# A change to a kernel

A Trainium2 kernel in raw Bass. Each change is traced through the code before it is run; then its result is given, and at the end why.

## The inputs

From the reference program:

~~~python
kernel_name = 'mk_flamingo_gated_d2_seqx_r4_b9a48d'
~~~

The reference program's inputs, by name, type and shape:

~~~text
x: float32 [16, 112, 256]
ctx_1024: float32 [16, 375, 256]
g_xattn: float32 [2]
g_ffn: float32 [2]
L0_xattn_Wq: float32 [16, 256, 16]
L0_xattn_bq: float32 [16, 16]
L0_xattn_Wk: float32 [16, 256, 16]
L0_xattn_bk: float32 [16, 16]
L0_xattn_Wv: float32 [16, 256, 16]
L0_xattn_bv: float32 [16, 16]
L0_xattn_Wo: float32 [256, 256]
L0_xattn_bo: float32 [256]
L0_ffn_router_w: float32 [256, 14]
L0_ffn_rms_w: float32 [14, 256]
L0_ffn_w1: float32 [14, 256, 512]
L0_ffn_w2: float32 [14, 512, 256]
L0_ffn_rms_w_s: float32 [2, 256]
L0_ffn_w1_s: float32 [2, 256, 512]
L0_ffn_w2_s: float32 [2, 512, 256]
L1_xattn_Wq: float32 [256, 256]
L1_xattn_bq: float32 [256]
L1_xattn_Wk: float32 [256, 256]
L1_xattn_bk: float32 [256]
L1_xattn_Wv: float32 [256, 256]
L1_xattn_bv: float32 [256]
L1_xattn_Wo: float32 [256, 256]
L1_xattn_bo: float32 [256]
L1_ffn_router_w: float32 [4, 256]
L1_ffn_rn_g: float32 [256]
L1_ffn_rn_b: float32 [256]
L1_ffn_w1: float32 [4, 256, 512]
L1_ffn_ln_g: float32 [4, 512]
L1_ffn_ln_b: float32 [4, 512]
L1_ffn_w2: float32 [4, 512, 256]
L1_ffn_on_g: float32 [256]
L1_ffn_on_b: float32 [256]
~~~

## The kernel

This version passes the check below. Parts that the changes do not touch are left out, as marked.

~~~python
from contextlib import ExitStack
import concourse.bass as bass
from concourse import mybir
ALU = mybir.AluOpType
ACT = mybir.ActivationFunctionType
AX = mybir.AxisListType.X
F32 = mybir.dt.float32
BF16 = mybir.dt.bfloat16
U32 = mybir.dt.uint32
P = 128
B, T, D = 16, 112, 256
S, SC, C = 375, 3, 125
# ... lines 13 to 15 left out
GB = 4
# ... lines 17 to 20 left out
E0, E0S, E1 = 14, 2, 4
QW = 2 * T
LN_EPS = 1e-5
# ... lines 24 to 29 stand in the diff
    engine.wait_ge(sem, value)
def three_products(nc, out, left, right, first=True, last=True):
# ... lines 32 to 37 left out
class Core:
    def __init__(self, nc, ctx):
# ... lines 40 to 50 stand in the diff
        self.tg_f = self.sb("tg_f", [P, 2], F32)
        self.mv = self.sb("mv", [T, B, 2], F32)
        self.rstd = self.sb("rstd", [T, B], F32)
        self.gate = self.sb("gate", [T, 2, B], F32)
        self.pos = self.sb("pos", [T, 2, B], mybir.dt.int32)
        self.rstd2 = self.sb("rstd2", [T, B], F32)
        self.ps = ctx.enter_context(nc.psum_tensor("ps", [P, 8, 512], F32))
    def sb(self, name, shape, dt, ctx=None):
        return (ctx or self.ctx).enter_context(self.nc.sbuf_tensor(name, shape, dt))
    def sem(self, name):
# ... lines 61 to 69 stand in the diff
        self.b, self.half, self.odd = b, half, odd
def turn(b):
    return Turn(b, b // 2, b % 2)
class Ring(Turn):
    def __init__(self, quarter, slot):
        super().__init__(4 * quarter + slot, 2 * quarter + slot // 2, slot % 2)
# ... lines 76 to 82 stand in the diff
        JJ = P // (2 * DH)
# ... lines 84 to 105 left out
        oT = sb("oT", [P, T], F32)
        rden = sb("rden", [T, 2, QH], F32)
# ... lines 108 to 113 stand in the diff
        psMX = k.ps[:, 4:6, :]
# ... lines 115 to 121 left out
        FILL = -(-NBLK // B)
# ... lines 123 to 128 left out
        first_q = [sem(f"qfirst{q}") for q in ("sp", "pool")]
# ... lines 130 to 135 left out
        rows = lambda g: slice(GB * g, GB * (g + 1))
# ... lines 137 to 140 left out
        one_set, ones_in, v_ones, passed, zero_set = sem("oneset"), sem("onesin"), sem("vones"), sem("passed"), sem("zeroset")
        ctx_in = [sem(f"ctxin{i}") for i in range(2)]
        a_full, a_hi, a_lo, y_full, y_used, y_st, y_var, act_q = (
            sem(s) for s in ("afull", "ahi", "alo", "yfull", "yused", "yst", "yvar", "actq"))
        k_sp, k_pool = ([sem(f"kin{q}{i}") for i in range(4)] for q in ("sp", "pool"))
# ... lines 146 to 166 left out
        def run(eng, emit):
# ... lines 168 to 170 left out
            with eng.Fori(0, 2) as i:
                for u in range(3, 7):
                    at = lambda r: Ring(i + (u + r) // 4, (u + r) % 4)
                    emit(at(-1), at(0), at(1), (at(3),), (at(4),), (at(5),))
            for b in range(11, B + 1):
                at = lambda r: ring(b + r) if b + r < B else None
# ... lines 177 to 194 left out
        def stack_queries(eng, batches, pieces, stacked):
# ... lines 196 to 202 stand in the diff
                    if not isinstance(l.b, int) or l.b >= 2:
                        sp.wait_ge(ctx_lo, l.b - 1)
                    sp.sem_inc(passed, 1)
                    sp.dma_start(ctxF[:, l.odd], a["ctxT"][bass.ds(l.b, 1)].rearrange("b (t p) s -> p (b t) s", p=P))\
# ... lines 207 to 239 left out
                def tokens(g):
                    sp.dma_start(k.xs[:, rows(g), :], a["x"][rows(g)].rearrange("b t d -> t b d")).then_inc(x_in[g], 16)
# ... lines 242 to 429 left out
            def _(act):
# ... lines 431 to 505 left out
                nc.scalar.activation(raw[:, 3], raw[:, 3], ACT.Copy, scale=k.tg_x[:, 0:1]).then_inc(wo_scaled, 1)
# ... lines 507 to 509 left out
                nc.scalar.activation(bo_b[:], bo_b[:], ACT.Copy, scale=k.tg_x[:T, 0:1]).then_inc(bo_scaled, 1)
# ... lines 511 to 515 left out
                def fill(b):
                    blocks = slice(FILL * b.b, min(FILL * (b.b + 1), NBLK)) if isinstance(b.b, int) else bass.ds(b.b * FILL, FILL)
                    count = blocks.stop - blocks.start if isinstance(b.b, int) else FILL
                    if count <= 0:
                        return
                    act.dma_start(xd.rearrange("(n p) d -> p n d", p=P)[:, blocks, :],
                                  zero[:].unsqueeze(1).broadcast_to([P, count, D])).then_inc(k.filled, 16)
                def emit(p, b, n, ws, x, l):
                    if b is not None and isinstance(b.b, int) and b.b == 0:
                        act.wait_ge(w_lo, 4)
                        act.wait_ge(zero_set, 1)
                    for s in range(NJ):
                        row, g = values_at(p, b, s)
                        if row is not None and s % 2 == 1:
                            act.wait_ge(pv_full, row.b * NH + g + 1)
                            at_least(act, o_full, row.b * NH + g)
                            nc.scalar.activation(oT[:], psPV, ACT.Copy).then_inc(o_copied, 1)
                        of, j = scores_at(p, b, s)
                        if of is not None:
                            act.wait_ge(st_full, of.b * NJ + j + 1)
                            at_least(act, pv_full, of.b * NH + j // 2 - 1)
                            nc.scalar.activation(Pf[:, j % PB], psST[:C, j % 2, :, 0:SC * T], ACT.Exp, scale=DH ** -0.5).then_inc(exp_done, 1)
# ... lines 538 to 547 left out
                        if b is not None and s == 6:
                            fill(b)
# ... lines 550 to 557 stand in the diff
                    pool.wait_ge(ctx_hi, row.b + 1)
                    nc.gpsimd.tensor_tensor(ctxL[:, row.odd], ctxF[:, row.odd], ctxH[:, row.odd], ALU.subtract).then_inc(ctx_lo, 1)
# ... lines 560 to 566 left out
                def emit(p, b, n, ws, x, l):
# ... lines 568 to 578 left out
                    elif b is not None and 8 <= b.b < 8 + NG:
# ... lines 580 to 582 left out
                        for r in range(GB * (b.b - 8), GB * (b.b - 7)):
                            nc.gpsimd.tensor_tensor(k.xs[:, r, :], k.xs[:, r, :], bo_b[:], ALU.add).then_inc(offset_done, 1)
# ... lines 585 to 588 left out
                pool.wait_ge(id_zero, 1)
                nc.gpsimd.affine_select(out=k.ident[:], in_=k.ident[:], compare_op=ALU.not_equal, fill=1.0,
# ... lines 591 to 596 stand in the diff
                low(1)
# ... lines 598 to 608 left out
                pool.wait_ge(k.filled, 16 * -(-NBLK // FILL))
                pool.wait_ge(offset_done, B)
            @block.vector
            def _(dve):
# ... lines 613 to 619 left out
                def normed(g):
                    dve.wait_ge(root_done, g + 1)
                    nc.vector.reciprocal(k.rstd[:, rows(g)], root[:, rows(g)]).then_inc(rstd_done, 1)
# ... lines 623 to 672 left out
                def finish(b, g):
# ... lines 674 to 676 left out
                    nc.vector.tensor_tensor(
                        attn[:, bass.ds(b.b, 1), g * QH * DH:(g + 1) * QH * DH].rearrange("p o (h d) -> p (o h) d", d=DH),
                        psO[:, :, 0:DH], rden[:, g % 2, :].unsqueeze(2).broadcast_to([T, QH, DH]), ALU.mult).then_inc(o_free, 1)
                def rows_low(g, t):
                    dve.wait_ge(a_hi, KD * g + t + 1)
                    nc.vector.scalar_tensor_tensor(aT[1][:, g % 2, t, :], psA(g, t), bias[:, 2, t:t + 1], aT[0][:, g % 2, t, :],
                                                   ALU.add, ALU.subtract).then_inc(a_lo, 1)
                def add_rows(n):
                    dve.wait_ge(y_full, n + 1)
                    nc.vector.tensor_tensor(k.xs[:, n, :], psY(n), k.xs[:, n, :], ALU.add).then_inc(y_used, 1)
                def row_moments(n):
                    dve.wait_ge(y_used, n + 1)
                    nc.vector.bn_stats(stats[:, n, :], k.xs[:, n, :]).then_inc(y_st, 1)
                def emit(p, b, n, ws, x, l):
# ... lines 691 to 693 left out
                    for s in range(NJ):
# ... lines 695 to 710 left out
                        if b is None and p is not None and s == 3:
# ... lines 712 to 717 stand in the diff
                for t in range(KD):
# ... lines 719 to 725 left out
                for r in range(B):
                    dve.wait_ge(y_st, r + 1)
                    nc.vector.bn_aggr(k.mv[:, r, :], stats[:, r, :]).then_inc(y_var, 1)
                dve.wait_ge(y_var, B)
def linker(engine, sem):
    count = [0]
    def link(ins):
        count[0] += 1
        ins.then_inc(sem, 1)
        engine.wait_ge(sem, count[0])
# ... lines 736 to 745 left out
def route(nc, k, name, router_dram, E, gate, eps, factor, ctx, rms=None, affine=None):
    EP = max(E, 8)
    sb = lambda n_, shape, dt: k.sb(f"{name}_r_{n_}", shape, dt, ctx)
    sem = lambda n_: k.sem(f"{name}_r_{n_}")
# ... lines 750 to 752 left out
    iota_i, iota = sb("iotai", [T, EP], mybir.dt.int32), sb("iota", [T, EP], F32)
# ... lines 754 to 756 left out
    ones = sb("ones", [P, T], F32)
    sums = sb("sums", [T, 2 * E], F32)
    r_in, iota_done, parts_done, sums_full, full, exp_ready, exp_done, step = (
# ... lines 760 to 766 stand in the diff
        @block.gpsimd
        def _(pool):
            nc.gpsimd.iota(iota_i[:], pattern=[[1, EP]], base=0, channel_multiplier=0).then_inc(iota_done, 1)
        @block.tensor
        def _(pe):
            pe.wait_ge(parts_done, 1)
            if affine:
                for t in range(KD):
                    last = nc.tensor.matmul(k.ps[:T, 1, 0:2 * E], ones[:], rt[:, t, :], start=t == 0, stop=t == KD - 1)
# ... lines 776 to 786 left out
        def _(dve):
            link = linker(dve, step)
            tt, ts = nc.vector.tensor_tensor, nc.vector.tensor_scalar
            dve.wait_ge(r_in, 16)
            dve.wait_ge(iota_done, 1)
            link(nc.vector.tensor_copy(iota[:], iota_i[:]))
            if affine:
                scale, offset, rstd = affine
# ... lines 795 to 864 left out
        self.scale = E0 + e if shared else e
# ... lines 866 to 872 left out
        self.block = u - 2 * SH if self.shared is None else None
# ... lines 874 to 877 left out
def l0_experts(nc, k, a, xd, yd, filled, ahead):
    with ExitStack() as ctx:
        sb = lambda name, shape, dt: k.sb("f0_" + name, shape, dt, ctx)
        sem = lambda name: k.sem("f0_" + name)
        E = E0
# ... lines 883 to 888 left out
        xg = sb("xg", [P, 3, D], F32)
# ... lines 890 to 892 left out
        yo = sb("yo", [P, 3, D], F32)
# ... lines 894 to 899 left out
        iota = sb("iota", [T, 2 * E + NBLK], F32)
# ... lines 901 to 905 left out
        top, gate = sb("top", [T, 2, B], F32), k.gate
        red, red2 = sb("red", [T, B], F32), sb("red2", [T, B], F32)
        cnt, nblk, incl, base = (sb(n_, [T, E], F32) for n_ in ("cnt", "nblk", "incl", "base"))
        cmp = yo[:T].rearrange("p i d -> p (i d)")
        ones_e = sb("ones", [T, E], F32)
        posf, pos = sb("posf", [T, 2, B], F32), k.pos
# ... lines 912 to 917 left out
        xg_in = [sem(f"xgin{i}") for i in range(3)]
        y_st = [sem(f"yst{i}") for i in range(3)]
        (rw_in, r_in, made, tri_done, w1_hi, w1_lo, w2_hi, w2_lo, eps_set, root_done, step, xn_dve,
         xn_act, x_full, x_hi, x_lo, rp_done, logits_done, exp_ready, exp_done, mb_done, rank_done, pos_done, bexp_done,
         scattered, t_full, t_hi, t_lo, up_full, act_done, h_hi, h_lo, y_full, y_out, ys_used, rms_done, ms_done, norm_done) = (
            sem(s) for s in ("rwin", "rin", "made", "tri", "w1hi", "w1lo", "w2hi", "w2lo", "epsset", "root",
# ... lines 924 to 953 left out
        def shared_before(u):
# ... lines 955 to 961 stand in the diff
                sp.dma_start(rw[:, E0:, :], a["F0_rms_w_s"]).then_inc(rw_in, 16)
# ... lines 963 to 976 left out
                for b in range(NBLK + XG_AHEAD):
                    if b < NBLK:
                        if b >= 3:
                            sp.wait_ge(t_full, b - 2)
                        sp.dma_start(xg[:, b % 3, :], xd[b * P:(b + 1) * P, :]).then_inc(xg_in[b % 3], 16)
                    d = b - XG_AHEAD
                    if d >= 0:
                        sp.wait_ge(y_out, d + 1)
                        sp.dma_start(yd[d * P:(d + 1) * P, :], yo[:, d % 3, :]).then_inc(y_st[d % 3], 16)
                for i in range(3):
                    sp.wait_ge(y_st[i], 16 * len(range(i, NBLK, 3)))
            @block.gpsimd
            def _(pool):
                nc.gpsimd.iota(iota_i[:, 0:E], pattern=[[-1, E]], base=E, channel_multiplier=0).then_inc(made, 1)
                nc.gpsimd.iota(iota_i[:, E:2 * E], pattern=[[P, E]], base=0, channel_multiplier=0).then_inc(made, 1)
                nc.gpsimd.iota(iota_i[:, 2 * E:], pattern=[[1, NBLK]], base=0, channel_multiplier=0).then_inc(made, 1)
                nc.gpsimd.memset(tri[:], 1.0).then_inc(tri_done, 1)
                pool.wait_ge(tri_done, 1)
                nc.gpsimd.affine_select(out=tri[:], in_=tri[:], compare_op=ALU.is_gt, fill=0.0, base=0,
                                        pattern=[[1, T]], channel_multiplier=-1).then_inc(tri_done, 1)
# ... lines 997 to 1035 left out
            def _(pe):
# ... lines 1037 to 1085 left out
                def up(s):
                    pe.wait_ge(w1_lo, s.shared + 1)
                    weights = lambda i, t, m: w1[i][:, SLOTS_S[s.shared], t, m * P:(m + 1) * P]
                    at = 2 * s.part * T
# ... lines 1090 to 1143 left out
            def _(act):
# ... lines 1145 to 1149 left out
                for b in range(0, B, GB):
                    nc.scalar.activation(k.xn[:, b, :], k.xs[:, b, :], ACT.Identity, bias=nmean[:, b:b + 1],
                                         scale=sc[:, b:b + 1]).then_inc(xn_act, 1)
# ... lines 1153 to 1214 left out
            def _(dve):
                link = linker(dve, step)
                tt, ts, stt = nc.vector.tensor_tensor, nc.vector.tensor_scalar, nc.vector.scalar_tensor_tensor
# ... lines 1218 to 1293 left out
                def place():
# ... lines 1295 to 1302 left out
                    at = cmp[:, E * E:E * E + 2 * B * E].rearrange("p (i b e) -> p i b e", i=2, b=B)
# ... lines 1304 to 1328 left out
                def add_shared(s):
                    dve.wait_ge(y_full, s.u + 1)
                    for q in range(2):
                        b = 2 * s.part + q
                        at_least(dve, ys_used, B * s.shared)
                        stt(k.xs[:, b, :], k.ps[:T, 4 + s.odd, q * D:(q + 1) * D], k.tg_f[:T, 0:1], k.xs[:, b, :],
                            ALU.mult, ALU.add).then_inc(ys_used, 1)
# ... lines 1336 to 1338 left out
                for s in range(-2, UNITS):
# ... lines 1340 to 1356 left out
                    if 0 <= s < len(LOADS) - FIRST_LOADS:
                        l = LOADS[FIRST_LOADS + s]
                        split1(l)
                        if LOW_POOL <= l.n < len(LOADS) - 1:
# ... lines 1361 to 1369 stand in the diff
        self.w1 = [sb(f"w1{p}", [P, E1, KD, HID], BF16) for p in ("hi", "lo")]
        self.w2 = [sb(f"w2{p}", [P, E1, HM, D], BF16) for p in ("hi", "lo")]
        self.ln = sb("ln", [P, 2, E1, HM], F32)
        self.on = sb("on", [T, 2, D], F32)
        self.offset = sb("offset", [T, E1], F32)
        self.logits = sb("logits", [T, B, E1], F32)
        self.gate = sb("gate", [T, 2, B], F32)
        self.pos = sb("pos", [T, 2, B], mybir.dt.int32)
        self.bexp = sb("bexp", [1, 2, NB1], mybir.dt.int32)
        self.trib = sb("trib", [T, 2, T], BF16)
        self.order, self.ones = sb("order", [T, E1], F32), sb("ones", [T, E1], F32)
        self.iota = sb("iota", [T, MOST + NB1], F32)
# ... lines 1382 to 1384 left out
        self.at = sb("at", [T, 2, HB, E1], F32)
# ... lines 1386 to 1389 left out
        self.nblk, self.incl, self.base = (sb(n, [T, E1], F32) for n in ("nblk", "incl", "base"))
# ... lines 1391 to 1416 left out
def gates(nc, f, link):
    ts = nc.vector.tensor_scalar
# ... lines 1419 to 1422 left out
    link(nc.vector.scalar_tensor_tensor(f.total[:], f.total[:], L1_GATE_EPS, f.sum[:], ALU.mult, ALU.add))
    link(ts(f.total[:], f.total[:], 1.0, None, ALU.add))
    link(nc.vector.reciprocal(f.gate[:, 0, :], f.total[:]))
    return nc.vector.tensor_tensor(f.gate[:, 1, :], f.gate[:, 0, :], f.sum[:], ALU.mult)
def bases(nc, f, link, h):
    tt, ts = nc.vector.tensor_tensor, nc.vector.tensor_scalar
    link(tt(f.grid[:], f.rank[:, HB, :].unsqueeze(2).broadcast_to([T, E1, MOST]),
            f.iota[:, 0:MOST].unsqueeze(1).broadcast_to([T, E1, MOST]), ALU.is_gt))
# ... lines 1431 to 1437 stand in the diff
    for i in range(2):
        link(tt(f.at[:, i], f.pick[:, h, i], f.tmp[:], ALU.mult))
    link(nc.vector.reduce_sum(f.posf[:], f.at[:], AX))
    return nc.vector.tensor_copy(f.pos[:, :, f.half(h)], f.posf[:])
def block_experts(nc, f, link, h):
    link(nc.vector.tensor_tensor(f.of[:], f.iota[0:1, MOST:].unsqueeze(2).broadcast_to([1, NB1, E1]),
                                 f.incl[0:1].unsqueeze(1).broadcast_to([1, NB1, E1]), ALU.is_ge))
    link(nc.vector.reduce_sum(f.bexf[:], f.of[:], AX))
    return nc.vector.tensor_scalar(f.bexp[:, h, :], f.bexf[:], float(E1 - 1), None, ALU.min)
# ... lines 1447 to 1449 left out
        last = nc.tensor.matmul(rank[:, d:, :], f.trib[:, 1, :], f.Mb[:, 0:HB + 1 - d, :], start=False, stop=d == HB)
    return last
def l1_attention(nc, k, a, yd, xd, f1, ahead):
    with ExitStack() as ctx:
        sb = lambda name, shape, dt: k.sb("a1_" + name, shape, dt, ctx)
        sem = lambda name: k.sem("a1_" + name)
# ... lines 1456 to 1468 left out
        yg = sb("yg", [T, 2, B, D], F32)
# ... lines 1470 to 1489 left out
        ones = sb("ones", [P, T], F32)
# ... lines 1491 to 1493 left out
        r_in, vec_in, rt_done, rp_done, off_full, off_done, w_hi, w_lo, log_full, log_done, on_done = (
# ... lines 1495 to 1500 stand in the diff
        SPLIT_FROM, LOW_FROM = 3, 4
# ... lines 1502 to 1505 left out
        yg_in = [sem(f"ygin{b}") for b in range(B)]
# ... lines 1507 to 1523 left out
        cols = lambda p: slice(2 * p * T, 2 * (p + 1) * T)
# ... lines 1525 to 1531 stand in the diff
                    if b >= CT:
# ... lines 1533 to 1553 left out
            def _(pool):
                def gather(b):
                    for i in range(2):
                        nc.gpsimd.indirect_dma_start(
                            out=yg[:, i, b, :], out_offset=None, in_=yd,
                            in_offset=bass.IndirectOffsetOnAxis(k.pos[:, i, b:b + 1], 0),
                            bounds_check=NBLK * P - 1, oob_is_err=True).then_inc(yg_in[b], 16)
                def scatter(i, b):
                    nc.gpsimd.indirect_dma_start(
                        out=xd, out_offset=bass.IndirectOffsetOnAxis(f1.pos[:, i, b:b + 1], 0),
                        in_=k.xn[:, b, :], in_offset=None, bounds_check=NBLK * P - 1, oob_is_err=True).then_inc(k.dispatched, 16)
# ... lines 1565 to 1575 left out
                rows = [(i, b) for b in range(HB) for i in range(2)]
                for i in range(FIRST, LAST):
# ... lines 1578 to 1590 left out
                    if batch(b):
# ... lines 1592 to 1594 left out
                        nc.gpsimd.tensor_tensor(k.xs[:, b, :], k.xs[:, b, :], cb[:], ALU.add).then_inc(cb_done, 1)
                        if b:
                            low_context(b)
# ... lines 1598 to 1603 stand in the diff
                                                pattern=[[1, T]], channel_multiplier=-1).then_inc(tri_done, 1)
                    if i == AGAIN:
# ... lines 1606 to 1608 left out
                    if i in SCATTERS:
                        if i == SCATTER:
                            pool.wait_ge(pos_done, 1)
                        for _ in range(SCATTERS[i]):
                            scatter(*rows.pop(0))
# ... lines 1614 to 1746 left out
            def _(act):
                def normed(b, rstd, nm, ready, done):
                    act.wait_ge(ready, b // 2 + 1)
                    nc.scalar.activation(k.xn[:, b, :], k.xs[:, b, :], ACT.Identity, bias=nm[:, b:b + 1],
                                         scale=rstd[:, b:b + 1]).then_inc(done, 1)
# ... lines 1752 to 1820 left out
            def _(dve):
                tt, ts, stt = nc.vector.tensor_tensor, nc.vector.tensor_scalar, nc.vector.scalar_tensor_tensor
# ... lines 1823 to 1876 left out
                for i in range(FIRST, LAST):
# ... lines 1878 to 1919 left out
                    if batch(i + 1):
# ... lines 1921 to 1926 left out
                        stt(k.xs[:, b, :], k.ps[:T, Y2, :D], k.tg_x[:T, 1:2], k.xs[:, b, :], ALU.mult, ALU.add).then_inc(y2_used, 1)
# ... lines 1928 to 1941 left out
                    if batch(i - 1):
# ... lines 1943 to 1946 left out
                        stt(k.xs[:, b, :], k.ps[:T, Y1, :D], rden[:, b:b + 1], k.xs[:, b, :], ALU.mult, ALU.add).then_inc(y1_used, 1)
# ... lines 1948 to 1951 left out
                        if b % 2 == 1:
                            p = b // 2
                            dve.wait_ge(var3_done, b + 1)
                            ts(v3[:, two(p)], mv3[:, two(p), 1], LN_EPS, None, ALU.add).then_inc(v3_ready, 1)
# ... lines 1956 to 1958 left out
                        x_low((i - 4) // 2, X3, xt3_hi, xt3_lo)
# ... lines 1960 to 1966 stand in the diff
                        nc.vector.memset(f1.trib[:, 1, :], 1.0).then_inc(made, 1)
                        nc.vector.memset(f1.Mb[:, HB, :], 0.0).then_inc(made, 1)
# ... lines 1969 to 1974 stand in the diff
                        block_experts(nc, f1, link, 0).then_inc(pos_done, 1)
                    if i == 8:
                        dve.wait_ge(vec_in, 64)
                        ts(f1.on[:], f1.on[:], k.tg_f[:T, 1:2], None, ALU.mult).then_inc(on_done, 1)
# ... lines 1979 to 1992 stand in the diff
        warm = sb("warm", [P, 1], F32)
        z = sb("z", [P, 2, HID], F32)
# ... lines 1995 to 2001 stand in the diff
        xg_in, y_st = [sem(f"xgin{i}") for i in range(RING)], [sem(f"yst{i}") for i in range(3)]
        yg_in = [sem(f"ygin{b}") for b in range(B)]
        (eps_set, x_full, x_hi, x_lo, up_full, st_done, var_done, std_done, rstd_done, shift_done, z_done, t_full, relu_done,
         r_hi, r_lo, y_full, y_out, exp_ready, exp_done, mb_done, rank_done, rank_read, pos_done, bexp_done, step,
         gates_done, beta_done, first_done, sum_done, fst_done, fvar_done, fstd_done, frstd_done, scale_done, x_done, stored, warmed) = (
            sem(s) for s in ("epsset", "xfull", "xhi", "xlo", "upfull", "st", "var", "std", "rstd", "shift", "z", "tfull",
                             "relu", "rhi", "rlo", "yfull", "yout", "expready", "exp", "mb", "rankdone", "rankread", "pos",
                             "bexp", "step", "gates", "beta", "first", "sum", "fst", "fvar", "fstd", "frstd", "scale",
# ... lines 2010 to 2023 stand in the diff
                    sp.wait_ge(x_done, j + 1)
                    sp.dma_start(a["out"][j], k.xs[:, j, :]).then_inc(stored, 16)
                late = list(range(B))
                for b in range(BLOCKS + AHEAD):
                    if b < BLOCKS:
                        if b % NB1 == 0:
# ... lines 2030 to 2042 stand in the diff
            @block.tensor
            def _(pe):
                expert = {}
                def expert_of(s):
                    return pe.value_load(f1.bexp[0:1, s // NB1, s % NB1:s % NB1 + 1], min_val=0, max_val=E1 - 1)
                def turned(g):
                    pe.wait_ge(xg_in[g % RING], 16 * (g // RING + 1))
# ... lines 2050 to 2094 left out
            def _(act):
                act.wait_ge(eps_set, 1)
                def x_high(g):
                    act.wait_ge(x_full, g + 1)
                    at_least(act, up_full, g - 1)
                    nc.scalar.activation(xgT[0][:, g % 2], k.ps[:, 6 + g % 2, 0:KD * P].rearrange("p (t n) -> p t n", t=KD),
                                         ACT.Copy).then_inc(x_hi, 1)
# ... lines 2102 to 2105 left out
                def relu(t, e, chunks):
                    for i in chunks:
                        nc.scalar.activation(rf[:, t % 2, i, :], k.ps[:, 2 + t % 2, i * P:(i + 1) * P], ACT.Relu,
                                             bias=ln[:, 1, bass.ds(e, 1), i], scale=ln[:, 0, bass.ds(e, 1), i]).then_inc(relu_done, 1)
                def normed(s):
                    act.wait_ge(shift_done, s + 1)
                    at_least(act, t_full, s - 1)
                    nc.scalar.activation(z[:, s % 2, :], k.ps[:, s % 2, :], ACT.Identity, bias=shift[:, s % 2:s % 2 + 1],
                                         scale=rstd[:, s % 2:s % 2 + 1]).then_inc(z_done, 1)
# ... lines 2115 to 2122 stand in the diff
                act.wait_ge(exp_ready, 1)
                nc.scalar.activation(f1.EX[:], f1.L[:], ACT.Exp).then_inc(exp_done, 1)
                nc.scalar.activation(warm[:], eps[:, 0:1], ACT.Sqrt).then_inc(warmed, 1)
                for n in STEPS:
                    g, s, t = (block_at(n + d) for d in (2, 0, -1))
                    if t is not None:
                        if t == NB1:
                            act.wait_ge(bexp_done, 1)
                        e = act.value_load(f1.bexp[0:1, t // NB1, t % NB1:t % NB1 + 1], min_val=0, max_val=E1 - 1)
# ... lines 2132 to 2146 left out
                for j in range(HB, B + 1):
                    if j < B:
                        first(j)
                    if j > HB:
# ... lines 2151 to 2172 stand in the diff
                for n in STEPS:
                    t = block_at(n - 1)
                    if t is not None:
# ... lines 2176 to 2196 stand in the diff
                tt, ts, stt = nc.vector.tensor_tensor, nc.vector.tensor_scalar, nc.vector.scalar_tensor_tensor
                nc.vector.memset(eps[:], LN_EPS).then_inc(eps_set, 1)
                def x_low(g):
# ... lines 2200 to 2205 stand in the diff
                    at_least(dve, std_done, s - 1)
# ... lines 2207 to 2212 left out
                    stt(shift[:, s % 2:s % 2 + 1], mv[:, s % 2, 0:1], -1.0, rstd[:, s % 2:s % 2 + 1],
                        ALU.mult, ALU.mult).then_inc(shift_done, 1)
                def high(t):
                    dve.wait_ge(relu_done, HM * t + HM)
                    at_least(dve, y_full, t - 1)
# ... lines 2218 to 2230 stand in the diff
                    nc.vector.bn_aggr(fmv[:, j, :], fstats[:, j, :]).then_inc(fvar_done, 1)
                def finish(j):
                    dve.wait_ge(fvar_done, j + 1)
                    stt(acc[:, j, :], acc[:, j, :], fmv[:, j, 0:1], on[:, 0, :], ALU.subtract, ALU.mult).then_inc(scale_done, 1)
# ... lines 2235 to 2239 left out
                    stt(k.xs[:, j, :], acc[:, j, :], frstd[:, j:j + 1], k.xs[:, j, :], ALU.mult, ALU.add).then_inc(x_done, 1)
# ... lines 2241 to 2244 left out
                for n in STEPS:
                    g, s, t, m = (block_at(n + d) for d in (2, 0, -1, -2))
# ... lines 2247 to 2253 left out
                    if m is not None:
# ... lines 2255 to 2260 stand in the diff
                        dve.wait_ge(gates_done, 1)
# ... lines 2262 to 2270 left out
                for j in range(HB, B + 1):
                    if j < B:
                        combine(j)
                    if j > HB:
# ... lines 2275 to 2281 stand in the diff
            sp.wait_ge(stored, 16)
def build(nc, a, out, stages=4):
    a = dict(a, out=out)
    with ExitStack() as ctx:
# ... lines 2286 to 2292 stand in the diff
            l0_experts(nc, k, a, xd, yd, k.filled, ahead)
            k.release()
        if stages >= 3:
            ahead.features(k, ctx, "a1_cT")
            f1 = Ready(nc, k, ctx)
# ... lines 2298 to 2305 stand in the diff
    import numpy as np
# ... lines 2307 to 2342 left out
~~~

## The check

Each version is built for the chip and then run in the instruction-level simulator with its race detector on. The run must end, and the outputs must be finite and agree with the reference within bounds. A version can fail by a data race, a semaphore race, a deadlock, NaN or inf, wrong values, a read of memory that it has not written, or a refusal by the build. The simulator fills memory that was never written with NaN and refuses most reads of bytes that still belong to an earlier tile.

## Change 1, to the kernel above

~~~diff
--- before.py
+++ after.py
@@ -24,6 +24,10 @@
 RMS_EPS = 1.1920929e-07
 L0_GATE_EPS, L1_GATE_EPS = 1e-9, 1e-8
 NBLK = (2 * N - E0 - (2 * N - E0) % P) // P + E0
+HB = B // 2
+NB1 = (2 * HB * T - E1 - (2 * HB * T - E1) % P) // P + E1
+MOST = -(-HB * T // P)
+SPARE = 2 * HB * T
 def at_least(engine, sem, value):
     if isinstance(value, int) and value <= 0:
         return
@@ -40,11 +44,13 @@
         self.nc, self.ctx = nc, ctx
         self.sems = []
         self.xs = self.sb("xs", [T, B, D], F32)
-        self.xn = self.sb("xn", [T, B, D], F32)
+        self.xn_wide = self.sb("xn", [T, B, D + 2], F32)
+        self.xn = self.xn_wide[:, :, 0:D]
         self.xT = [self.sb(f"xT_{p}", [P, KD, N], BF16) for p in ("hi", "lo")]
         self.ident = self.sb("ident", [P, P], F32)
         self.filled = nc.alloc_semaphore(name="filled")
         self.dispatched = nc.alloc_semaphore(name="dispatched")
+        self.rows_filled = nc.alloc_semaphore(name="rows_filled")
         self.g_x = self.sb("g_x", [P, 2], F32)
         self.g_f = self.sb("g_f", [P, 2], F32)
         self.tg_x = self.sb("tg_x", [P, 2], F32)
@@ -61,9 +67,8 @@
         self.sems.append(self.nc.alloc_semaphore(name=name))
         return self.sems[-1]
     def release(self):
-        self.nc.all_engine_barrier()
         self.nc.clear_and_free_semaphores(self.sems)
-        self.nc.all_engine_barrier()
+        self.nc.all_engine_barrier(sem_only=True)
         self.sems = []
 class Turn:
     def __init__(self, b, half, odd):
@@ -76,7 +81,7 @@
         self.quarter, self.slot = quarter, slot
 def ring(b):
     return Ring(b // 4, b % 4)
-def l0_attention(nc, k, a, xd):
+def l0_attention(nc, k, a, xd, xw):
     with ExitStack() as ctx:
         sb = lambda name, shape, dt: k.sb("a0_" + name, shape, dt, ctx)
         sem = lambda name: k.sem("a0_" + name)
@@ -108,6 +113,8 @@
         attn = k.xn
         aT = [sb(f"aT_{p}", [P, 2, KD, GT], BF16) for p in ("hi", "lo")]
         zero = sb("zero", [P, D], F32)
+        spare_i, spare = sb("sparei", [P, NB1], mybir.dt.int32), sb("spare", [P, NB1, 2], F32)
+        spare_made, spare_set = k.sem("a0_sparemade"), k.sem("a0_spareset")
         ONES = 200
         one = sb("one", [4 * KD * JJ * S // ONES, ONES], BF16)
         psST = k.ps[:, 0:4, :].rearrange("p (u h) n -> p u h n", u=2)
@@ -196,7 +203,7 @@
             for jj, h, i, part in pieces:
                 eng.dma_start(stkQ[SIDE * h + DH * i:SIDE * h + DH * (i + 1), jj, batches],
                               QS[2 * DH * jj + DH * h:2 * DH * jj + DH * (h + 1), part, batches]).then_inc(stacked, 16)
-        with nc.Block() as block:
+        with nc.Block(no_gpsimd_drain=True) as block:
             @block.sync
             def _(sp):
                 def load(l):
@@ -550,8 +557,13 @@
                         for row in x[0:1] if s == 1 else x[1:] if s == 4 else ():
                             cast(row)
                 run(act, emit)
+                act.wait_ge(spare_set, 1)
+                blank_rows = xw.rearrange("(n p) d -> p n d", p=P)
+                act.dma_start(blank_rows[:, :, 0:D], zero[:].unsqueeze(1).broadcast_to([P, NB1, D])).then_inc(k.rows_filled, 16)
+                act.dma_start(blank_rows[:, :, D:], spare[:]).then_inc(k.rows_filled, 16)
                 for t in range(KD):
                     rows_high(LAST, t)
+                act.wait_ge(k.rows_filled, 32)
             @block.gpsimd
             def _(pool):
                 def low_context(row):
@@ -591,6 +603,7 @@
                                         base=0, pattern=[[-1, P]], channel_multiplier=1).then_inc(id_done, 1)
                 nc.gpsimd.memset(V[:], 0.0).then_inc(v_zero, 1)
                 nc.gpsimd.memset(zero[:], 0.0).then_inc(zero_set, 1)
+                nc.gpsimd.iota(spare_i[:], pattern=[[P, NB1]], base=SPARE, channel_multiplier=1).then_inc(spare_made, 1)
                 pool.wait_ge(v_zero, 1)
                 nc.gpsimd.memset(V[:, :, :, :, DH], 1.0).then_inc(v_ones, 1)
                 low(0)
@@ -712,6 +725,8 @@
                             for r in range(3):
                                 row_moments(r)
                 run(dve, emit)
+                dve.wait_ge(spare_made, 1)
+                nc.vector.tensor_copy(spare[:], spare_i[:].unsqueeze(2).broadcast_to([P, NB1, 2])).then_inc(spare_set, 1)
                 done = 3
                 for r in range(done, done + 4):
                     row_moments(r)
@@ -760,7 +775,7 @@
         sem(s) for s in ("in", "iota", "parts", "sumsfull", "full", "expready", "exp", "step"))
     over = lambda ap: ap.unsqueeze(2).broadcast_to([T, B, EP])
     logits = k.ps[:T, 0, 0:B * E].rearrange("p (b e) -> p b e", e=E)
-    with nc.Block() as block:
+    with nc.Block(no_gpsimd_drain=True) as block:
         @block.sync
         def _(sp):
             sp.dma_start(raw[:], router_dram).then_inc(r_in, 16)
@@ -955,7 +970,7 @@
             return min(max(0, u), 2 * SH)
         def blocks_before(u):
             return max(0, u - 2 * SH)
-        with nc.Block() as block:
+        with nc.Block(no_gpsimd_drain=True) as block:
             @block.sync
             def _(sp):
                 sp.dma_start(rw[:, 0:E0, :], a["F0_rms_w"]).then_inc(rw_in, 16)
@@ -1361,9 +1376,6 @@
                             split2(l)
                         if l.n == len(LOADS) - 1:
                             last2(l)
-HB = B // 2
-NB1 = (2 * HB * T - E1 - (2 * HB * T - E1) % P) // P + E1
-MOST = -(-HB * T // P)
 class Ready:
     def __init__(self, nc, k, ctx):
         sb = lambda name, shape, dt: k.sb("f1_" + name, shape, dt, ctx)
@@ -1431,7 +1443,7 @@
     link(nc.vector.reduce_sum(f.nblk[:], f.grid[:], AX))
     link(nc.vector.tensor_tensor_scan(f.incl[:], f.ones[:], f.nblk[:], 0.0, ALU.mult, ALU.add))
     link(tt(f.base[:], f.incl[:], f.nblk[:], ALU.subtract))
-    link(ts(f.base[:], f.base[:], float(P), float(h * NB1 * P), ALU.mult, ALU.add))
+    link(ts(f.base[:], f.base[:], float(P), None, ALU.mult))
 def places(nc, f, link, h):
     tt = nc.vector.tensor_tensor
     link(tt(f.tmp[:], f.rank[:, 0:HB, :], f.over_b(f.base[:]), ALU.add))
@@ -1495,6 +1507,7 @@
             sem(s) for s in ("rin", "vecin", "rtdone", "rpdone", "offfull", "offdone", "whi", "wlo", "logfull", "logdone", "ondone"))
         tri = sb("tri", [T, T], F32)
         iota_i = sb("iotai", [T, MOST + NB1], mybir.dt.int32)
+        row_i = sb("rowi", [T, HB], mybir.dt.int32)
         rank = k.ps[:T, Y2, 288:288 + (HB + 1) * E1].rearrange("p (b e) -> p b e", e=E1)
         (tri_done, iota_done, made, d_step, mb_done, rank_done, rank_read, pos_done) = (
             sem(s) for s in ("tri", "iota", "made", "dstep", "mb", "rank", "rankread", "pos"))
@@ -1525,7 +1538,7 @@
         two = lambda p: slice(2 * p, 2 * p + 2)
         in_pair = lambda b: slice((b % 2) * T, (b % 2 + 1) * T)
         ps_pair = lambda bank: k.ps[:, bank, 0:KD * 2 * T].rearrange("p (t q) -> p t q", t=KD)
-        with nc.Block() as block:
+        with nc.Block(no_gpsimd_drain=True) as block:
             @block.sync
             def _(sp):
                 def load(b):
@@ -1598,6 +1611,7 @@
                     if i == 1:
                         nc.gpsimd.iota(iota_i[:, 0:MOST], pattern=[[P, MOST]], base=0, channel_multiplier=0).then_inc(iota_done, 1)
                         nc.gpsimd.iota(iota_i[:, MOST:], pattern=[[1, NB1]], base=0, channel_multiplier=0).then_inc(iota_done, 1)
+                        nc.gpsimd.iota(row_i[:], pattern=[[2 * T, HB]], base=0, channel_multiplier=2).then_inc(iota_done, 1)
                         nc.gpsimd.memset(tri[:], 1.0).then_inc(tri_done, 1)
                         pool.wait_ge(tri_done, 1)
                         nc.gpsimd.affine_select(out=tri[:], in_=tri[:], compare_op=ALU.is_gt, fill=0.0, base=0,
@@ -1960,7 +1974,7 @@
                     if i == 2:
                         router()
                     if i == 4:
-                        dve.wait_ge(iota_done, 2)
+                        dve.wait_ge(iota_done, 3)
                         nc.vector.tensor_copy(f1.iota[:], iota_i[:]).then_inc(made, 1)
                         dve.wait_ge(tri_done, 2)
                         nc.vector.tensor_copy(f1.trib[:, 0, :], tri[:]).then_inc(made, 1)
@@ -1969,6 +1983,7 @@
                         nc.vector.memset(f1.ones[:], 1.0).then_inc(made, 1)
                         for e in range(E1):
                             nc.vector.memset(f1.order[:, e:e + 1], float(E1 - e)).then_inc(made, 1)
+                        nc.vector.tensor_copy(k.xn_wide[:, HB:, D:], row_i[:].unsqueeze(2).broadcast_to([T, HB, 2])).then_inc(made, 1)
                     if i == RANK:
                         places(nc, f1, link, 0).then_inc(pos_done, 1)
                     if i == RANK + 1:
@@ -1979,14 +1994,17 @@
                 dve.wait_ge(log_full, NP)
                 nc.vector.tensor_copy(f1.logits[:, f1.half(1)], logits[:, f1.half(1), :]).then_inc(log_done, 1)
                 dve.wait_ge(log_done, 2)
-def l1_experts(nc, k, a, f1, xd, yd):
+def l1_experts(nc, k, a, f1, xd, yd, xw, yt):
     with ExitStack() as ctx:
         sb = lambda name, shape, dt: k.sb("f1_" + name, shape, dt, ctx)
         sem = lambda name: k.sem("f1_" + name)
         w1, w2, ln, on = f1.w1, f1.w2, f1.ln, f1.on
         BLOCKS = 2 * NB1
         RING, AHEAD = 4, 6
-        xg = sb("xg", [P, RING, D], F32)
+        xg = sb("xg", [P, RING, D + 2], F32)
+        rows_of = sb("rowsof", [P, NB1], mybir.dt.int32)
+        rows_read, second_rows = sem("rowsread"), sem("secondrows")
+        y_sent = [sem(f"ysent{i}") for i in range(3)]
         xgT = [sb(f"xgT{p}", [P, 2, KD, P], BF16) for p in ("hi", "lo")]
         stats, mv = sb("stats", [P, 2, 6], F32), sb("mv", [P, 2, 2], F32)
         std, rstd, shift, eps = (sb(n, [P, 2], F32) for n in ("std", "rstd", "shift", "eps"))
@@ -1995,7 +2013,7 @@
         rf = sb("rf", [P, 2, HM, P], F32)
         rh, rl = sb("rh", [P, 2, HM, P], BF16), sb("rl", [P, 2, HM, P], BF16)
         yo = sb("yo", [P, 3, D], F32)
-        yg = sb("yg", [T, 2, B, D], F32)
+        yg = sb("yg", [T, B, 2, D], F32)
         acc = sb("acc", [T, B, D], F32)
         fstats, fmv = sb("fstats", [T, B, 6], F32), sb("fmv", [T, B, 2], F32)
         fstd, frstd = sb("fstd", [T, B], F32), sb("frstd", [T, B], F32)
@@ -2010,14 +2028,15 @@
                              "x", "stored", "warmed"))
         rank = k.ps[:T, 5, D:D + (HB + 1) * E1].rearrange("p (b e) -> p b e", e=E1)
         block_at = lambda n: n if 0 <= n < BLOCKS else None
-        STEPS = range(-2, BLOCKS + 5)
+        STEPS = range(-2, BLOCKS + 6)
         GATES, RANK, PLACE, SCATTER = 0, 1, 2, 3
-        GATHER, COMBINE = NB1 + 4, NB1 + 6
-        gathers_of = lambda n: (n - GATHER) // 2 if n >= GATHER and (n - GATHER) % 2 == 0 and (n - GATHER) // 2 < HB else None
+        GATHER, COMBINE = NB1 + 4, NB1 + 7
         first_of = lambda n: (n - COMBINE) // 2 if n >= COMBINE and (n - COMBINE) % 2 == 0 and (n - COMBINE) // 2 < HB else None
         second_of = lambda n: first_of(n - 1)
-        STORE = NB1 + 11
-        with nc.Block() as block:
+        STORE = NB1 + 12
+        gathered = lambda j: 32 if j < HB else 16
+        sent = lambda i, end: len([m for m in range(NB1, end) if m % 3 == i])
+        with nc.Block(no_gpsimd_drain=True) as block:
             @block.sync
             def _(sp):
                 def store(j):
@@ -2030,13 +2049,22 @@
                             sp.wait_ge(k.dispatched, 16 * 2 * HB * (b // NB1 + 1))
                         if b >= RING:
                             sp.wait_ge(x_full, b - RING + 1)
-                        sp.dma_start(xg[:, b % RING, :], xd[b * P:(b + 1) * P, :]).then_inc(xg_in[b % RING], 16)
+                        at_least(sp, rows_read, b - RING - NB1 + 1)
+                        if b < NB1:
+                            sp.dma_start(xg[:, b % RING, 0:D], xd[b * P:(b + 1) * P, :]).then_inc(xg_in[b % RING], 16)
+                        else:
+                            sp.dma_start(xg[:, b % RING, :], xw[(b - NB1) * P:(b - NB1 + 1) * P, :]).then_inc(xg_in[b % RING], 16)
                     d = b - AHEAD
-                    if d >= 0:
+                    if 0 <= d < NB1:
                         sp.wait_ge(y_out, d + 1)
                         sp.dma_start(yd[d * P:(d + 1) * P, :], yo[:, d % 3, :]).then_inc(y_st[d % 3], 16)
                     if b >= STORE and (b - STORE) % 2 == 0:
                         store(late.pop(0))
+                for i in range(3):
+                    sp.wait_ge(y_sent[i], 16 * sent(i, BLOCKS))
+                for j in range(HB, B):
+                    at = 2 * T * (j - HB)
+                    sp.dma_start(yg[:, j], yt[at:at + 2 * T, :].rearrange("(t i) d -> t i d", i=2)).then_inc(yg_in[j], 16)
                 for j in late:
                     store(j)
                 sp.wait_ge(stored, 16 * B)
@@ -2115,8 +2143,8 @@
                 def first(j):
                     if j == 0:
                         act.wait_ge(gates_done, 1)
-                    act.wait_ge(yg_in[j], 32)
-                    nc.scalar.activation(acc[:, j, :], yg[:, 0, j, :], ACT.Copy, scale=f1.gate[:, 0, j:j + 1]).then_inc(first_done, 1)
+                    act.wait_ge(yg_in[j], gathered(j))
+                    nc.scalar.activation(acc[:, j, :], yg[:, j, 0, :], ACT.Copy, scale=f1.gate[:, 0, j:j + 1]).then_inc(first_done, 1)
                 def last_deviation(j):
                     act.wait_ge(fvar_done, j + 1)
                     nc.scalar.activation(fstd[:, j:j + 1], fmv[:, j, 1:2], ACT.Sqrt, bias=eps[:T, 0:1]).then_inc(fstd_done, 1)
@@ -2151,22 +2179,27 @@
                         last_deviation(j - 1)
             @block.gpsimd
             def _(pool):
-                rows = [(i, b) for b in range(HB, B) for i in range(2)]
+                rows = [(i, b) for i in range(2) for b in range(HB, B)]
                 def low(t):
                     pool.wait_ge(r_hi, t + 1)
                     at_least(pool, y_full, t - 1)
                     nc.gpsimd.tensor_tensor(rl[:, t % 2], rf[:, t % 2], rh[:, t % 2], ALU.subtract).then_inc(r_lo, 1)
                 def scatter(i, b):
                     nc.gpsimd.indirect_dma_start(
-                        out=xd, out_offset=bass.IndirectOffsetOnAxis(f1.pos[:, i, b:b + 1], 0),
-                        in_=k.xn[:, b, :], in_offset=None, bounds_check=NBLK * P - 1, oob_is_err=True).then_inc(k.dispatched, 16)
-                def gather(j):
-                    written = NB1 if j < HB else BLOCKS
-                    for i in range(2):
-                        nc.gpsimd.indirect_dma_start(
-                            out=yg[:, i, j, :], out_offset=None, in_=yd[0:written * P, :],
-                            in_offset=bass.IndirectOffsetOnAxis(f1.pos[:, i, j:j + 1], 0),
-                            bounds_check=written * P - 1, oob_is_err=True).then_inc(yg_in[j], 16)
+                        out=xw, out_offset=bass.IndirectOffsetOnAxis(f1.pos[:, i, b:b + 1], 0),
+                        in_=k.xn_wide[:, b, :], in_offset=None, bounds_check=NB1 * P - 1, oob_is_err=True)\
+                        .then_inc(k.dispatched, 16)
+                def gather(j, i):
+                    nc.gpsimd.indirect_dma_start(
+                        out=yg[:, j, i, :], out_offset=None, in_=yd,
+                        in_offset=bass.IndirectOffsetOnAxis(f1.pos[:, i, j:j + 1], 0),
+                        bounds_check=NB1 * P - 1, oob_is_err=True).then_inc(yg_in[j], 16)
+                def send(m):
+                    pool.wait_ge(y_out, m + 1)
+                    pool.wait_ge(rows_read, m - NB1 + 1)
+                    nc.gpsimd.indirect_dma_start(
+                        out=yt, out_offset=bass.IndirectOffsetOnAxis(rows_of[:, m - NB1:m - NB1 + 1], 0),
+                        in_=yo[:, m % 3, :], in_offset=None, bounds_check=SPARE + NB1 * P - 1, oob_is_err=True).then_inc(y_sent[m % 3], 16)
                 def add_beta(j):
                     nc.gpsimd.tensor_tensor(k.xs[:, j, :], k.xs[:, j, :], on[:, 1, :], ALU.add).then_inc(beta_done, 1)
                 plain = list(range(B))
@@ -2176,21 +2209,23 @@
                         low(t)
                     if n == SCATTER:
                         pool.wait_ge(pos_done, 1)
+                    if len(rows) == HB:
+                        pool.wait_ge(k.dispatched, 16 * 3 * HB)
+                        nc.gpsimd.tensor_tensor(k.xn_wide[:, HB:, D], k.xn_wide[:, HB:, D], f1.ones[:, 0:1].broadcast_to([T, HB]), ALU.add).then_inc(second_rows, 1)
+                        pool.wait_ge(second_rows, 1)
                     if n >= SCATTER and rows:
                         scatter(*rows.pop(0))
                         scatter(*rows.pop(0))
                     elif plain and n >= 1:
                         add_beta(plain.pop(0))
-                    if gathers_of(n) is not None:
-                        j = gathers_of(n)
-                        if j == 0:
+                    if 0 <= n - GATHER < 2 * HB:
+                        if n == GATHER:
                             for i in range(3):
                                 pool.wait_ge(y_st[i], 16 * len(range(i, NB1, 3)))
-                        gather(j)
-                for i in range(3):
-                    pool.wait_ge(y_st[i], 16 * len(range(i, BLOCKS, 3)))
-                for j in range(HB, B):
-                    gather(j)
+                        gather((n - GATHER) // 2, (n - GATHER) % 2)
+                    m = block_at(n - 2)
+                    if m is not None and m >= NB1:
+                        send(m)
             @block.vector
             def _(dve):
                 link = linker(dve, step)
@@ -2200,6 +2235,9 @@
                     dve.wait_ge(x_hi, g + 1)
                     tt(xgT[1][:, g % 2], k.ps[:, 6 + g % 2, 0:KD * P].rearrange("p (t n) -> p t n", t=KD), xgT[0][:, g % 2],
                        ALU.subtract).then_inc(x_lo, 1)
+                def row_numbers(g):
+                    dve.wait_ge(xg_in[g % RING], 16 * (g // RING + 1))
+                    nc.vector.tensor_copy(rows_of[:, g - NB1:g - NB1 + 1], xg[:, g % RING, D:D + 1]).then_inc(rows_read, 1)
                 def moments(s):
                     dve.wait_ge(up_full, s + 1)
                     nc.vector.bn_stats(stats[:, s % 2, :], k.ps[:, s % 2, :]).then_inc(st_done, 1)
@@ -2218,13 +2256,15 @@
                     nc.vector.tensor_copy(rh[:, t % 2], rf[:, t % 2]).then_inc(r_hi, 1)
                 def out(m):
                     dve.wait_ge(y_full, m + 1)
-                    if m >= 3:
+                    if 3 <= m < NB1 + 3:
                         dve.wait_ge(y_st[m % 3], 16 * (m // 3))
+                    elif m >= 3:
+                        dve.wait_ge(y_sent[m % 3], 16 * sent(m % 3, m - 2))
                     nc.vector.tensor_copy(yo[:, m % 3, :], k.ps[:, 4 + m % 2, 0:D]).then_inc(y_out, 1)
                 def combine(j):
-                    dve.wait_ge(yg_in[j], 32)
+                    dve.wait_ge(yg_in[j], gathered(j))
                     dve.wait_ge(first_done, j + 1)
-                    stt(acc[:, j, :], yg[:, 1, j, :], f1.gate[:, 1, j:j + 1], acc[:, j, :], ALU.mult, ALU.add).then_inc(sum_done, 1)
+                    stt(acc[:, j, :], yg[:, j, 1, :], f1.gate[:, 1, j:j + 1], acc[:, j, :], ALU.mult, ALU.add).then_inc(sum_done, 1)
                     dve.wait_ge(sum_done, j + 1)
                     nc.vector.bn_stats(fstats[:, j, :], acc[:, j, :]).then_inc(fst_done, 1)
                     dve.wait_ge(fst_done, j + 1)
@@ -2255,6 +2295,8 @@
                         out(m)
                     if g is not None:
                         x_low(g)
+                        if g >= NB1:
+                            row_numbers(g)
                     if n == GATES:
                         dve.wait_ge(exp_done, 1)
                         gates(nc, f1, link).then_inc(gates_done, 1)
@@ -2275,7 +2317,7 @@
                         finish(j - 1)
 def store(nc, k, out):
     stored = k.sem("stored")
-    with nc.Block() as block:
+    with nc.Block(no_gpsimd_drain=True) as block:
         @block.sync
         def _(sp):
             sp.dma_start(out.rearrange("b t d -> t b d"), k.xs[:]).then_inc(stored, 16)
@@ -2286,7 +2328,8 @@
         k = Core(nc, ctx)
         xd = nc.dram_tensor("f0_xd", (NBLK * P, D), F32, kind="Internal").ap()
         yd = nc.dram_tensor("f0_yd", (NBLK * P, D), F32, kind="Internal").ap()
-        l0_attention(nc, k, a, xd)
+        xw = nc.dram_tensor("f1_xw", (NB1 * P, D + 2), F32, kind="Internal").ap()
+        l0_attention(nc, k, a, xd, xw)
         k.release()
         ahead = Ahead(nc, k, ctx)
         if stages >= 2:
@@ -2298,8 +2341,9 @@
             l1_attention(nc, k, a, yd, xd, f1, ahead)
             k.release()
         if stages >= 4:
-            y1 = nc.dram_tensor("f1_yd", (2 * NB1 * P, D), F32, kind="Internal").ap()
-            l1_experts(nc, k, a, f1, xd, y1)
+            y1 = nc.dram_tensor("f1_yd", (NB1 * P, D), F32, kind="Internal").ap()
+            yt = nc.dram_tensor("f1_yt", (SPARE + NB1 * P, D), F32, kind="Internal").ap()
+            l1_experts(nc, k, a, f1, xd, y1, xw, yt)
         else:
             store(nc, k, out)
 def kernel(**inputs):
~~~

### Trace

1. Hunks in order.
   - HB, NB1 and MOST move up and SPARE is added.
   - `xn` becomes a D-wide view of `xn_wide` [T,B,D+2]; semaphore `rows_filled` is added.
   - `release` loses its first barrier, and the second becomes `sem_only`.
   - The Blocks take `no_gpsimd_drain=True`.
   - l0_attention gains `spare_i`, `spare` and two fills of DRAM `xw`.
   - `bases` drops the half offset.
   - l1_attention gains `row_i`, a third `iota_done`, and a copy into columns D: of `xn_wide`.
   - l1_experts widens `xg`, adds `rows_of`, `rows_read`, `second_rows` and `y_sent`, reorders `yg`, scatters into `xw`, sends output blocks to `yt`, and loads second-half `yg` directly. STEPS, COMBINE and STORE shift by one.
   - `build` makes `xw`, `yt` and a smaller `f1_yd`.

2. Constants: HB=8, 2·HB·T=1792, (1792-4)%128=124, so NB1=1664/128+4=17. MOST=7, SPARE=1792, BLOCKS=34. `xw` has 2176 rows and `yt` has 3968. B, T, P and E1 are defined above the new place, so the move is sound.

3. Is a clear in `release` unordered with a last wait? The Block end is what joins the engines. The removed barrier followed such an end. The clear still precedes the remaining barrier, so the next stage cannot increment a semaphore early. Does the missing Pool drain leave Pool work open? In l0_attention Pool ends on `pool.wait_ge(offset_done, B)`; the route iota is awaited through `iota_done`. Scatters left in flight increment `k.dispatched`, which is never released, and read `k.xn` and `f1.pos`, which outlive the block. The Pool code of l0_experts is partly left out. The printed lines show no open increment.

4. Who writes `xw`? ACT writes columns 0:D from `zero` (`zero_set` was awaited earlier in its stream) and columns D: from `spare` after `spare_set`. DVE copies `spare_i` after `spare_made`. The values are 1792+128n+p, i.e. 1792..3967, exact in fp32. The two DMAs share `rows_filled`, but the only wait is for the full 32, so a partial count cannot pass. Could ACT and DVE block each other here? DVE makes the copy right after `run`, before waiting for ACT's `rows_high(LAST, t)`; ACT needs only that copy. This closes.

5. `xn_wide` columns D: for b≥8 are written by DVE at i==4, after `iota_done` 3, which matches three iotas. The value is 2·T·(b-8)+2t. First-half scatters use `k.xn`, only D wide, matching `xd`. Second-half scatters send 258 elements into rows of 258. The extra `made` increment is last on the in-order DVE queue, so earlier counts still name the same instructions. The attention store `p o (h d) -> p (o h) d` merges a dimension of size 1, so the row step of 258 does no harm.

6. `k.dispatched`: 16 first-half scatters give 256. Can second-half scatters satisfy SP's wait for 256? Pool reaches n=3 only after `low` of earlier blocks, which needs loads SP issued after that wait. So no. Rows are now (0,8..15) then (1,8..15). Steps n=3..6 pop eight. At n=7 `len(rows)==HB`, and the wait is 16·24=384, exactly what has been issued, so all reads of `xn_wide` have ended. Pool adds `f1.ones` to column D, then waits `second_rows` before scattering. The operands are SBUF [T,8], legal on GpSimd. After two pops the length is 6, so the add occurs once. Steps 7..10 finish at 512, which is what SP's wait at b=17 asks for.

7. Does the wait at b=17 deadlock? SP at b=16 needed y_out 11, so DVE step 12. Pool step 10 needs only early blocks, and blocks through 16 are loaded. DVE first needs block 17 at n=15. No cycle.

8. Without the offset, `f1.pos` for half 1 lies in 0..2175, fitting `bounds_check=NB1 * P - 1` on `xw`. `f1_yd` is now only for half 0, whose gathers use the same bound.

9. `xg`: the first row number is at g=17, slot 1. The wait is 16·5=80, and loads 1,5,9,13,17 make five. Columns D: are written by load 17 before the read. Load 21 into slot 1 waits `rows_read` 21-4-17+1=1 and x_full 18. At the last, g=33, column 16 of `rows_of` is written. At g≤16 only 0:D is written; the Tensor reads in `turned` are left out, while the PSUM result is KD·P=D wide.

10. `yo` slots: m=17 waits y_st[2] ≥ 80 and stores 2,5,8,11,14 are five. m=18 and 19 need 96, six stores each. m=20 waits y_sent[2] ≥ 16·sent(2,18)=16, send 17. m=33 waits sent(0,31)=5, sends 18,21,24,27,30. Each send follows `y_out` m+1, and the next on that semaphore follows the wait, so counts cannot mix.

11. Send deadlock? Pool at n=m+2 waits `out(m)` from DVE step n. That needs y_full m+1, hence `low(m)` from Pool step n-1, and send m-3 from Pool step n-3. Both are earlier. DVE's `high(n-1)` does not need Pool's send. No cycle.

12. Gathers: n=21 waits all 17 `y_st` stores; SP issues block 16's at b=22, before its first output store at b=29. Gathers run n=21..36; batch j is complete by n=22+2j, while combine is at 24+2j. Batch 7 combines at n=38 and finishes at 39, the last of `range(-2, 40)`. SP store 0 at b=29 needs x_done from step 25, needing load 27; later stores keep pace.

13. Second half: is every `yt` row 0..1791 written? Each (t,j,i) is one dispatched row carrying 2T(j-8)+2t+i, and i=1 comes from the add. Padding rows use distinct spare numbers, within bound 3967, so no duplicate index lands in one DMA. The Trainium skill's DMA page requires unique indices and a completion wait before a dependent DMA; SP waits all `y_sent` totals, then loads [T,2,D] with one 16 increment, and `gathered(j)` is 16. The shapes match `yg[:, j]`.

14. SBUF growth is small: 128 bytes for `xn`, 204 for the spares, 32 for `rowi`, 100 in l1_experts. The total cannot be formed.

15. No printed line fails. The riskiest access is the row number travelling with the scattered row, whose change to odd values is closed by the wait for 384 and `second_rows`; after that comes the thinned barrier in `release`, which rests on the Block end. A pass is forecast, with left-out lines as the residual risk.

Verdict before the run: it passes the check (chance of passing: 82 in 100).

### Result

The version passed the check. It also gave the right result on a Trainium2 chip.

## Why change 1 passed

A near version failed with a data race:

~~~text
RaceCondition: Single-core race (core 0)
WRITE(f1_yt) without proper synchronization with prior op WRITE(f1_yt) that updates f1_ysent2 to 96, but this WRITE only waited on f1_ysent2 >= 80 since its last clear or decrement (464 increments before that are not counted). Both are SDMA packets (numbered per (queue, engine) ring, over the whole run, in the order their producers registered them): prior is packet #435 on SWDGE queue 0 (qPoolDynamic) engine 1; current is packet #437 on SWDGE queue 0 (qPoolDynamic) engine 1: same ring (engine 1), but no packet from #435 up to (not including) #437 carries DMB or WB, and a bit on the later packe [cut]
[cut]
~~~

From that version to this one (the hunks that bear on the fault; 8 others are left out):

~~~diff
--- before.py
+++ after.py
@@ -113,7 +113,6 @@
         attn = k.xn
         aT = [sb(f"aT_{p}", [P, 2, KD, GT], BF16) for p in ("hi", "lo")]
-        blank = sb("blank", [P, D + 1], F32)
-        zero = blank[:, 0:D]
-        spare = sb("spare", [P, 1], mybir.dt.int32)
+        zero = sb("zero", [P, D], F32)
+        spare_i, spare = sb("sparei", [P, NB1], mybir.dt.int32), sb("spare", [P, NB1, 2], F32)
         spare_made, spare_set = k.sem("a0_sparemade"), k.sem("a0_spareset")
         ONES = 200
@@ -560,9 +559,10 @@
                 run(act, emit)
                 act.wait_ge(spare_set, 1)
-                act.dma_start(xw.rearrange("(n p) d -> p n d", p=P),
-                              blank[:].unsqueeze(1).broadcast_to([P, NB1, D + 1])).then_inc(k.rows_filled, 16)
+                blank_rows = xw.rearrange("(n p) d -> p n d", p=P)
+                act.dma_start(blank_rows[:, :, 0:D], zero[:].unsqueeze(1).broadcast_to([P, NB1, D])).then_inc(k.rows_filled, 16)
+                act.dma_start(blank_rows[:, :, D:], spare[:]).then_inc(k.rows_filled, 16)
                 for t in range(KD):
                     rows_high(LAST, t)
-                act.wait_ge(k.rows_filled, 16)
+                act.wait_ge(k.rows_filled, 32)
             @block.gpsimd
             def _(pool):
@@ -603,6 +603,6 @@
                                         base=0, pattern=[[-1, P]], channel_multiplier=1).then_inc(id_done, 1)
                 nc.gpsimd.memset(V[:], 0.0).then_inc(v_zero, 1)
-                nc.gpsimd.memset(blank[:], 0.0).then_inc(zero_set, 1)
-                nc.gpsimd.iota(spare[:], pattern=[[1, 1]], base=SPARE, channel_multiplier=1).then_inc(spare_made, 1)
+                nc.gpsimd.memset(zero[:], 0.0).then_inc(zero_set, 1)
+                nc.gpsimd.iota(spare_i[:], pattern=[[P, NB1]], base=SPARE, channel_multiplier=1).then_inc(spare_made, 1)
                 pool.wait_ge(v_zero, 1)
                 nc.gpsimd.memset(V[:, :, :, :, DH], 1.0).then_inc(v_ones, 1)
@@ -727,6 +727,5 @@
                 run(dve, emit)
                 dve.wait_ge(spare_made, 1)
-                dve.wait_ge(zero_set, 1)
-                nc.vector.tensor_copy(blank[:, D:], spare[:]).then_inc(spare_set, 1)
+                nc.vector.tensor_copy(spare[:], spare_i[:].unsqueeze(2).broadcast_to([P, NB1, 2])).then_inc(spare_set, 1)
                 done = 3
                 for r in range(done, done + 4):
@@ -2201,5 +2200,5 @@
                     nc.gpsimd.indirect_dma_start(
                         out=yt, out_offset=bass.IndirectOffsetOnAxis(rows_of[:, m - NB1:m - NB1 + 1], 0),
-                        in_=yo[:, m % 3, :], in_offset=None, bounds_check=SPARE + P - 1, oob_is_err=True).then_inc(y_sent[m % 3], 16)
+                        in_=yo[:, m % 3, :], in_offset=None, bounds_check=SPARE + NB1 * P - 1, oob_is_err=True).then_inc(y_sent[m % 3], 16)
                 def add_beta(j):
                     nc.gpsimd.tensor_tensor(k.xs[:, j, :], k.xs[:, j, :], on[:, 1, :], ALU.add).then_inc(beta_done, 1)
@@ -2345,5 +2343,5 @@
         if stages >= 4:
             y1 = nc.dram_tensor("f1_yd", (NB1 * P, D), F32, kind="Internal").ap()
-            yt = nc.dram_tensor("f1_yt", (SPARE + P, D), F32, kind="Internal").ap()
+            yt = nc.dram_tensor("f1_yt", (SPARE + NB1 * P, D), F32, kind="Internal").ap()
             l1_experts(nc, k, a, f1, xd, y1, xw, yt)
         else:
~~~

The riskiest place is the block sends into `yt`. Up to three sends can be open, since DVE waits for a slot's old send only when `yo` reuses it. Padding rows are sent too, so their targets must differ between blocks.

The passing kernel fills them from `iota(spare_i[:], pattern=[[P, NB1]], base=SPARE, channel_multiplier=1)`: padding at row 128n+p of `xw` carries 1792+128n+p, and `yt` has 3968 rows. Real rows carry their own number in 0..1791. No two sends share a row.

The near version had `pattern=[[1, 1]]`, a single `blank` column broadcast to all blocks, and `yt` of `SPARE + P` rows. Padding at p went to 1792+p in every block. Its message reports two writes of `f1_yt`. `f1_ysent2` reaches 96 with the sixth send of slot 2 (17, 20, 23, 26, 29, 32), so the prior write is block 32's. `out(32)` waits for 80. The later write is likely `send(33)`, which has no wait on block 32's send. The message itself says the shared ring does not order them, and the Trainium skill's DMA page agrees. The rule comes from both.

The trace in hindsight. Step 13 decided it: "Padding rows use distinct spare numbers, within bound 3967" is the property the near version lacked. Its conclusion covers only duplicates inside one DMA; the near version had none there, and failed between two sends. Step 10 counted the `y_sent` waits correctly but did not ask whether open sends of different slots share rows. The final ranking named the 384 wait and `release` instead. Step 3 rests on what a Block end does and on left-out Pool code, and step 9 left the Tensor reads of `xg` open. The pass settles these for the simulator, and the space sum left unformed in step 14 for the build; the correct chip result shows no harm in that run.

To carry over. When several indirect scatters into one DRAM tensor may be open together, check that their target rows, padding rows included, differ between the scatters, or that each waits for the earlier one's completion semaphore.
